# A change to a kernel

A Trainium2 kernel in raw Bass. Each change is traced through the code before it is run; then its result is given, and at the end why.

## The inputs

From the reference program:

~~~python
kernel_name = 'mk_gps_d1_gnn_r8_b9fd58'
~~~

The reference program's inputs, by name, type and shape:

~~~text
x: float32 [1250, 512]
src: int32 [20000]
dst: int32 [20000]
edge_attr_8: float32 [20000, 8]
L0_gnn_Wq: float32 [512, 512]
L0_gnn_bq: float32 [512]
L0_gnn_Wk: float32 [512, 512]
L0_gnn_bk: float32 [512]
L0_gnn_Wv: float32 [512, 512]
L0_gnn_bv: float32 [512]
L0_gnn_Wo: float32 [512, 512]
L0_gnn_bo: float32 [512]
L0_mix_w_qkv: float32 [1536, 512]
L0_mix_w_out: float32 [512, 512]
L0_mix_gamma: float32 [512]
L0_ffn_Wg: float32 [512, 8]
L0_ffn_W1: float32 [8, 512, 1024]
L0_ffn_b1: float32 [8, 1024]
L0_ffn_W2: float32 [8, 1024, 512]
L0_ffn_b2: float32 [8, 512]
~~~

## The kernel

This version passes the check below. Parts that the changes do not touch are left out, as marked.

~~~python
import numpy as np
import concourse.bass as bass
from concourse import mybir
from contextlib import ExitStack
F32, BF16, I32 = mybir.dt.float32, mybir.dt.bfloat16, mybir.dt.int32
F32R = mybir.dt.float32r
ALU, ACT, AX = mybir.AluOpType, mybir.ActivationFunctionType, mybir.AxisListType
P = 128
N, D = 1250, 512
HEADS, DK = 8, 64
E = 20000
NT = (N + P - 1) // P
NPAD = NT * P
LAST = N - (NT - 1) * P
KC = D // P
EPS = 1e-5
EP = 125
ET = E // EP
EG = 4
GROUPS = ET // EG
# ... lines 21 to 26 stand in the diff
ROWS = N + E // S
RT = (ROWS + P - 1) // P
MG = (RT + 3) // 4
REC = 2 + HEADS
BIG = 1e30
NOBODY = 1e6
NONODE = 4096.0
YW = DK + 1
NE, HID = 8, 1024
HC = HID // P
TOPK = 2
XT = (TOPK * N + NE * (P - 1) + NE) // P
# ... lines 39 to 41 left out
class Steps:
    def __init__(self, eng, sem):
        self.eng, self.sem, self.done, self.base, self.k = eng, sem, 0, None, 0
    def link(self, ins):
        ins.then_inc(self.sem, 1)
        self.k += 1
        self.eng.wait_ge(self.sem, self.k + (self.done if self.base is None else self.base))
# ... lines 49 to 56 left out
def gps_layer(nc, x, src, dst, edge_attr, Wq, bq, Wk, bk, Wv, bv, Wo, bo, w_qkv, w_out, gamma,
              Wg, W1, b1, W2, b2, out):
    ctx = ExitStack()
    with ctx:
        base = ((nc.sbuf_base + 63) // 64) * 64
        def at(name, kb, shape, dt=F32):
            return place(name, shape, dt, base + int(kb * KB))
# ... lines 64 to 67 left out
        def sem(name):
            return ctx.enter_context(nc.semaphore(name))
# ... lines 70 to 85 left out
        bias_q = at("bias_q", 6, [P, D])
        bias_k = at("bias_k", 8, [P, D])
        bias_v = at("bias_v", 10, [P, D])
# ... lines 89 to 94 left out
        before = at("before", 97, [P, 2, EG, P], BF16)
# ... lines 96 to 104 left out
        onehot_loT = at("onehot_loT", 128, [P, ET, P], BF16)
        onehot_hi = at("onehot_hi", 168, [P, ET, NT], BF16)
# ... lines 107 to 109 left out
        first_b = at("first_b", 191.5, [P, ET, 2, NT], BF16)
# ... lines 111 to 114 left out
        parts = at("parts", 174, [P, ET, 2])
# ... lines 116 to 128 left out
        XNT = at("XNT", 36, [P, KC, NPAD])
        Wqkv = at("Wqkv", 56, [P, 3, KC, D])
        send = [at(f"send{j}", 80 + 2 * j, [P, D]) for j in range(2)]
        xn = [at(f"xn{j}", 84 + 2 * j, [P, D]) for j in range(2)]
        XNs = at("XNs", 88, [P, KC, P])
        raw = at("raw", 56, [P, 12, D])
# ... lines 135 to 156 left out
        table = at("table", 6, [P, RT, S, REC])
        YR = at("YR", 44, [P, RT, HEADS, YW])
# ... lines 159 to 161 left out
        logit = at("logit", 145.125, [P, KVB, S, HEADS])
        prob = at("prob", 145.625, [P, KVB, S, HEADS])
        rowmax = at("rowmax", 143.5625, [P, RT, HEADS])
        rowfloor = at("rowfloor", 146.125, [P, HEADS])
        idx = [at(f"idx{b}", 13.6875 + 0.03125 * b, [P, S + 1], I32) for b in range(KVB)]
        nodes8 = at("nodes8", 202, [P, RT, HEADS])
        LT = at("LT", 148, [HEADS, RT * P])
        seg = at("seg", 173.25, [HEADS, RT * P + 1])
        nodes_c = at("nodes_c", 198.4375, [HEADS, 4 * P + 1])
        node_off = at("node_off", 205.5, [P, RT])
        Mrow = at("Mrow", 202, [P, RT, HEADS])
        onehot_n = at("onehot_n", 148, [P, 4, 2 * P])
        Y = at("Y", 176, [P, NT + 1, HEADS, YW])
        yden = at("yden", 202, [P, NT, HEADS])
# ... lines 176 to 179 left out
        hn = at("hn", 72, [P, NT, D])
# ... lines 181 to 183 left out
        rl, rp, rt, both, pos_e, before_t, total_t, upto_t = (
            at(n, 189 + 0.375 * i, [P, NT, NE]) for i, n in enumerate(
                ["rl", "rp", "rt", "both", "pos_e", "before_t", "total_t", "upto_t"]))
# ... lines 187 to 190 left out
        pos_i = at("pos_i", 193.75, [P, TOPK, NT], I32)
# ... lines 192 to 202 left out
        W1_s = at("W1_s", 124, [P, 2, 2, KC * HID], F32R)
        W2_s = at("W2_s", 60, [P, 2, 2, HC * D], F32R)
# ... lines 205 to 209 left out
        back = at("back", 36, [P, 4, D])
        psum = ctx.enter_context(nc.psum_tensor("psum", [P, 8, 512], F32))
        bank = [psum[:, i, :] for i in range(8)]
        def bf(b):
            return bank[b][:, 0:256].bitcast(BF16)
        sent_h = nc.dram_tensor("tokens_by_expert", [XT * P, D], F32, kind="Internal").ap()
        got_y = nc.dram_tensor("expert_rows", [XT * P, D], F32, kind="Internal").ap()
        q_dram = nc.dram_tensor("q_rows", [NPAD, D], F32, kind="Internal").ap()
        x_dram = nc.dram_tensor("residual", [NPAD, D], F32, kind="Internal").ap()
        kv_dram = nc.dram_tensor("kv_rows", [NPAD, 2 * D], F32, kind="Internal").ap()
        table_d = nc.dram_tensor("sorted_edges", [RT * P * S, REC], F32, kind="Internal").ap()
        names = """consts edges_in pad_ready x_in empty_ready empty_out onehot_lo_ready loT_psum loT_ready
            same_psum before_ready counts_psum counts_ready first_ready rowcount_ready prefix_psum
            found_psum places_ready staged dve gp xn_ready tr_psum tr_done unit_psum send_ready
# ... lines 224 to 234 stand in the diff
        gath = [sem(f"gathered{j}") for j in range(KVB)]
        sent = [sem(f"sent{j}") for j in range(2)]
        hrow_in = [sem(f"hrow_in{j}") for j in range(2)]
        y_out = [sem(f"y_out{j}") for j in range(2)]
# ... lines 239 to 245 stand in the diff
            assert GROUPS == TURN * NT
            for g in range(TURN):
                step(g, 0, g, max(0, 2 - g), 0)
            with eng.Fori(1, NT - 1) as n:
# ... lines 250 to 256 left out
        def _(sp):
# ... lines 258 to 261 left out
            sp.dma_start(src_i[0:EP, :], src.rearrange("(p t) -> p t", t=ET)).then_inc(q.edges_in, 16)
            sp.dma_start(dst_i[0:EP, :], dst.rearrange("(p t) -> p t", t=ET)).then_inc(q.edges_in, 16)
            sp.dma_start(att[0:EP, :], edge_attr.rearrange("(p t) h -> p (t h)", t=ET)).then_inc(q.edges_in, 16)
            for i, w in enumerate((Wq, Wk, Wv)):
                sp.dma_start(Wqkv[:, i, :, :], w.rearrange("(k p) d -> p k d", p=P)).then_inc(wts["wqkv"], 16)
            def row(to, b, arrived):
                sp.dma_start(to[:, :], b.rearrange("(a d) -> a d", a=1).broadcast_to([P, D])).then_inc(arrived, 16)
            for t, b in ((bias_q, bq), (bias_k, bk), (bias_v, bv), (bias_o, bo)):
                row(t, b, wts["bias"])
            sp.wait_ge(q.empty_ready, 1)
            sp.dma_start(table_d.rearrange("(p r) c -> p (r c)", p=P), empty[:, :, :]).then_inc(q.empty_out, 16)
            sp.wait_ge(q.zero_ready, 1)
# ... lines 274 to 286 stand in the diff
                sp.wait_ge(scat[j], 16 * (ET // 2))
            sp.dma_start(table[:, :, :, :], table_d.rearrange("(t p s) c -> p t (s c)", p=P, s=S)
                         .rearrange("p t (s c) -> p t s c", s=S)).then_inc(wts["table"], 16)
            for i in range(NT):
                sp.wait_ge(q.x_done, i + 1)
# ... lines 292 to 295 left out
            sp.dma_start(Wo_s[:, :, :], Wo.rearrange("(k p) d -> p k d", p=P)).then_inc(wts["wo"], 16)
            def load_up(e):
                sp.dma_start(W1_s[:, (e + 1) % 2, 1, :].bitcast(F32).rearrange("p (k h) -> p k h", k=KC),
                             W1[e, :, :].rearrange("(k p) h -> p k h", p=P)).then_inc(w1_in[e % 2], 16)
            def load_down(e):
                sp.dma_start(W2_s[:, (e + 1) % 2, 1, :].bitcast(F32).rearrange("p (k d) -> p k d", k=HC),
                             W2[e, :, :].rearrange("(k p) d -> p k d", p=P)).then_inc(w2_in[e % 2], 16)
# ... lines 303 to 310 left out
            sp.dma_start(Wg_s[:, :, :], Wg.rearrange("(k p) e -> p k e", p=P)).then_inc(wts["wg"], 16)
            sp.wait_ge(q.owners_ready, 1)
            for e in range(2):
                load_bias(b2_s, b2, e, b2_in)
            sp.wait_ge(q.tokens_sent, 16 * NT * TOPK)
            load_down(1)
            for e in range(2, NE):
                last = sp.value_load(tile_end_i[0:1, e - 2:e - 1], min_val=1, max_val=XT)
                sp.wait_ge(q.hid_psum, last)
                load_up(e)
                sp.wait_ge(q.hid_biased, last)
                load_bias(b1_s, b1, e, b1_in)
                sp.wait_ge(q.ye_psum, last)
                load_down(e)
                sp.wait_ge(q.ye_ready, last + 2)
                load_bias(b2_s, b2, e, b2_in)
            for i in range(NT):
                sp.wait_ge(q.combined, TOPK * (i + 1))
# ... lines 329 to 331 left out
        def _(gp):
# ... lines 333 to 361 left out
            gp.memset(empty[:, :, 2:REC], -BIG).then_inc(q.empty_ready, 1)
            gp.wait_ge(q.places_ready, 1)
            gp.wait_ge(q.empty_out, 16)
            def scatter(n, b, left):
# ... lines 366 to 369 left out
                gp.tensor_copy(stage_r[b][:, :, :], records[:, bass.ds(n * SG, SG), :]).then_inc(q.staged, 1)
                gp.wait_ge(q.staged, n + 1)
                apart(gp)
                for j in range(SG):
                    gp.indirect_dma_start(table_d, bass.IndirectOffsetOnAxis(ap=stage_i[b][0:EP, j:j + 1], axis=0),
                                          stage_r[b][0:EP, j, :], None,
                                          bounds_check=RT * P * S - 1, oob_is_err=False).then_inc(scat[b], 16)
# ... lines 377 to 385 left out
                gp.wait_ge(q.kv_zero, b + 1)
# ... lines 387 to 394 stand in the diff
                gp.wait_ge(q.idx_ready, t + 1)
                apart(gp)
                gp.indirect_dma_start(QG[b][:, :], None, q_dram,
                                      bass.IndirectOffsetOnAxis(ap=idx[b][:, S:S + 1], axis=0),
                                      bounds_check=N - 1, oob_is_err=False).then_inc(gath[b], 16)
                for s in range(S):
                    gp.indirect_dma_start(KV[b][:, s, :], None, kv_dram,
                                          bass.IndirectOffsetOnAxis(ap=idx[b][:, s:s + 1], axis=0),
                                          bounds_check=N - 1, oob_is_err=False).then_inc(gath[b], 16)
# ... lines 404 to 408 left out
            with gp.Fori(0, (RT - KVB) // KVB) as n:
# ... lines 410 to 412 left out
                    gather(n * KVB + u + KVB, u)
            for t in range(RT // KVB * KVB, RT):
                gp.wait_ge(q.y_psum, t - KVB + 1)
                gather(t, t % KVB)
            gp.wait_ge(q.w_exp, 1)
            with gp.Fori(0, RT) as t:
# ... lines 419 to 450 stand in the diff
                    gp.wait_ge(q.combined, m - 3)
                gp.indirect_dma_start(back[:, m % 4, :], None, got_y, bass.IndirectOffsetOnAxis(ap=pos_i[:, k, i:i + 1], axis=0),
                                      bounds_check=XT * P - 1, oob_is_err=False).then_inc(back_in[m % 4], 16)
        @block.scalar
        def _(act):
            act.wait_ge(q.consts, 1)
            act.wait_ge(q.var_ready, 1)
            act.activation(rstd[:, :], mv[:, :, 1], ACT.Sqrt, bias=eps_c[:, :]).then_inc(q.std_ready, 1)
            def transposed(g, to):
                act.wait_ge(q.tr_psum, g + 1)
                act.copy(to, bank[g % 2][:, :].rearrange("p (a b) -> p a b", a=KC)).then_inc(q.tr_done, 1)
            for i in range(NT):
                transposed(i, XNT[:, :, i * P:(i + 1) * P])
            act.wait_ge(q.tr_done, NT)
            act.copy(XNs[:, :, :], XNT[:, :, 0:P]).then_inc(q.xs_ready, 1)
            def sort_act(g, n, u, first, last):
                if not last:
                    act.wait_ge(q.loT_psum, g + 1)
# ... lines 469 to 475 stand in the diff
                    act.wait_ge(q.counts_psum, g - 1)
                    apart(act)
                    bk = bank[4 + u % 2]
                    act.copy(count[:, bass.ds((g - 2) * EG, EG), :], bk[:, 0:EG * NT].rearrange("p (a b) -> p a b", a=EG))
                    act.copy(within[:, bass.ds((g - 2) * EG, EG), :],
# ... lines 481 to 488 stand in the diff
            for g in range(12):
                transposed(NT + 4 + g, mixT[:, :, g * P:(g + 1) * P])
            for i in range(NT):
                act.wait_ge(q.q_sub, i + 1)
                act.activation(qs[i % 2][:, :], qs[i % 2][:, :], ACT.Exp).then_inc(q.q_exp, 1)
                if i >= 1:
                    act.wait_ge(q.qt_psum, i)
                    act.copy(QT[:, :, (i - 1) * P:i * P], bank[(i - 1) % 2][:, :].rearrange("p (a b) -> p a b", a=KC)).then_inc(q.qt_done, 1)
            act.wait_ge(q.qt_psum, NT)
            act.copy(QT[:, :, (NT - 1) * P:NPAD], bank[(NT - 1) % 2][:, :].rearrange("p (a b) -> p a b", a=KC)).then_inc(q.qt_done, 1)
# ... lines 499 to 503 left out
            for i in range(NT):
                act.wait_ge(q.ke_psum, i + 1)
                act.copy(KE[0:rows_of(i), i, :], bank[i % 2][0:rows_of(i), :]).then_inc(q.ke_done, 1)
            for i in range(NT):
                act.wait_ge(q.mixvar_ready, i + 1)
                act.activation(rstd[:, i:i + 1], mv[:, i, 1:2], ACT.Sqrt, bias=eps_c[:, :]).then_inc(q.mixstd_ready, 1)
            act.wait_ge(q.x_done, NT)
            act.nop().then_inc(q.y_copied, KVB)
# ... lines 512 to 520 left out
            def copy_rows(t, b):
                act.wait_ge(q.y_psum, t + 1)
                apart(act)
                act.copy(YR[:, bass.ds(t, 1), :, 0:DK],
                         bank[b][:, :].rearrange("p (a h d) -> p a h d", a=1, h=HEADS)).then_inc(q.y_copied, 1)
            exp_rows(0, 0)
            with act.Fori(0, RT // KVB) as n:
# ... lines 528 to 530 left out
            copy_rows(RT - 1, (RT - 1) % KVB)
            for g in range(MG):
# ... lines 533 to 538 stand in the diff
                act.wait_ge(q.yt_psum, i + 1)
                act.copy(YT[:, :, i * P:(i + 1) * P], bank[i % 2][:, :].rearrange("p (a b) -> p a b", a=KC)).then_inc(q.yt_done, 1)
            act.wait_ge(q.var_ready, 2)
            act.activation(rstd[:, :], mv[:, :, 1], ACT.Sqrt, bias=eps_c[:, :]).then_inc(q.std_ready, 1)
            for i in range(NT):
                act.wait_ge(q.ht_psum, i + 1)
                act.copy(HT[:, :, i * P:(i + 1) * P], bank[i % 2][:, :].rearrange("p (a b) -> p a b", a=KC)).then_inc(q.ht_done, 1)
# ... lines 546 to 555 left out
            def tokens_high(i, b, more=True):
# ... lines 557 to 560 left out
                act.copy(hTt[:, b, 0, :, :], bank[0][:, :].rearrange("p (a b) -> p a b", a=KC)).then_inc(q.th_high, 1)
            def hidden(i, b):
# ... lines 563 to 565 left out
                act.copy(hidT[:, 0, :, :], psum[:, 3:5, :].rearrange("p a (c n) -> p (a c) n", c=4)).then_inc(q.hidT_high, 1)
            act.wait_ge(q.tokens_sent, 16 * NT * TOPK)
# ... lines 568 to 584 left out
        def _(pe):
# ... lines 586 to 596 left out
            pe.wait_ge(wts["wqkv"], 48)
            def sort_pe(g, n, u, first, last):
                if not last:
                    pe.wait_ge(q.onehot_lo_ready, g + 1)
                    for c in range(EG):
                        mm = nc.tensor.transpose(bf(u % 2)[:, c * P:(c + 1) * P], onehot_lo[:, u, c, :], identb[:, :])
                    mm.then_inc(q.loT_psum, 1)
# ... lines 604 to 612 stand in the diff
                    if not isinstance(g, int) or g >= 4:
                        pe.wait_ge(q.counts_ready, g - 3)
# ... lines 615 to 655 stand in the diff
                if u >= 2:
                    pe.wait_ge(q.lin_done, u - 1)
                for c in range(KC):
                    mm = nc.tensor.matmul(bank[2 + u % 2][:, :], XNT[:, c, i * P:(i + 1) * P], w_of(c), start=c == 0, stop=c == KC - 1)
# ... lines 660 to 709 left out
            pe.wait_ge(q.x_done, NT)
# ... lines 711 to 723 left out
            pe.wait_ge(q.nodes_ready, 1)
            pe.wait_ge(q.y_copied, RT + KVB)
            for g in range(MG):
                if g >= 2:
                    pe.wait_ge(q.lt_done, g - 1)
                    pe.wait_ge(q.seg_chunk, g - 1)
                ts = range(4 * g, min(RT, 4 * g + 4))
                for t in ts:
                    nc.tensor.transpose(bank[g % 2][0:HEADS, (t % 4) * P:(t % 4 + 1) * P], rowmax[:, t, :], ident[:, :])
                for t in ts:
                    mm = nc.tensor.transpose(bank[2 + g % 2][0:HEADS, (t % 4) * P:(t % 4 + 1) * P], nodes8[:, t, :], ident[:, :])
                mm.then_inc(q.lt_psum, 1)
            pe.wait_ge(q.m_scan, 1)
# ... lines 737 to 755 stand in the diff
                if i >= 2:
                    pe.wait_ge(q.yt_done, i - 1)
# ... lines 758 to 760 left out
            pe.wait_ge(wts["wo"], 16)
# ... lines 762 to 768 left out
            for i in range(NT):
                pe.wait_ge(q.h_ready, i + 1)
                if i >= 2:
                    pe.wait_ge(q.ht_done, i - 1)
                for c in range(KC):
                    mm = nc.tensor.transpose(bank[i % 2][:, c * P:(c + 1) * P], hn[:, i, c * P:(c + 1) * P], ident[:, :])
                mm.then_inc(q.ht_psum, 1)
            pe.wait_ge(wts["wg"], 16)
            pe.wait_ge(q.wo_done, NT)
            pe.wait_ge(q.ht_done, NT)
# ... lines 779 to 782 left out
            pe.wait_ge(q.both_ready, 1)
            nc.tensor.matmul(bank[3][:, 0:NT * NE], low_f[:, :], both[:, :, :].rearrange("p t e -> p (t e)"), start=True, stop=True)
            nc.tensor.matmul(bank[4][:, 0:NT * NE], ones_f[:, :], both[:, :, :].rearrange("p t e -> p (t e)"), start=True, stop=True).then_inc(q.ranks_psum, 1)
            pe.wait_ge(q.owners_ready, 1)
# ... lines 787 to 842 left out
        def _(dve):
# ... lines 844 to 851 left out
            dve.nop().then_inc(q.var_ready, 1)
            dve.wait_ge(q.std_ready, 1)
            v.link(V_.reciprocal(rstd[:, :], rstd[:, :]))
            for i in range(NT):
                if i >= 2:
                    dve.wait_ge(q.tr_psum, i - 1)
                V_.tensor_scalar(xn[i % 2][:, :], X[:, i, :], mv[:, i, 0:1], rstd[:, i:i + 1], ALU.subtract, ALU.mult).then_inc(q.xn_ready, 1)
# ... lines 859 to 864 left out
            v.link(V_.tensor_tensor(onehot_hi[:, :, :], iota10[:, :].unsqueeze(1).broadcast_to([P, ET, NT]),
                                    hi_b[:, :].unsqueeze(2).broadcast_to([P, ET, NT]), ALU.is_equal))
            V_.tensor_copy(records[:, :, 0], dst_i[:, :])
# ... lines 868 to 877 stand in the diff
                        dve.wait_ge(q.counts_psum, g - 3)
                    V_.tensor_tensor(onehot_lo[:, u, :, :], iotab[:, :].unsqueeze(1).broadcast_to([P, EG, P]),
                                     lo_b[:, bass.ds(g * EG, EG)].unsqueeze(2).broadcast_to([P, EG, P]), ALU.is_equal).then_inc(q.onehot_lo_ready, 1)
                if not first:
                    dve.wait_ge(q.same_psum, g - 1)
                    if not isinstance(g, int) or g >= 4:
# ... lines 884 to 890 stand in the diff
            dve.wait_ge(q.counts_ready, ET // EG)
# ... lines 892 to 894 left out
            dve.wait_ge(q.dve, v.done + v.k)
            v.link(V_.tensor_scalar(deg[:, :], upto[:, ET - 1, :], float(S - 1), None, ALU.add))
            v.link(V_.tensor_copy(deg_i[:, :], deg[:, :]))
# ... lines 898 to 903 stand in the diff
            v.link(V_.tensor_copy(tot[:, :], bank[3][:, NT:2 * NT]))
            v.link(V_.tensor_tensor_scan(blk0[:, :], tot[:, :], zeros_r[:, 0:NT], 0.0, ALU.add, ALU.add))
            v.link(V_.tensor_tensor(blk0[:, :], blk0[:, :], tot[:, :], ALU.subtract))
            v.link(V_.tensor_tensor(start4[:, :], rows_in[:, :], blk0[:, :], ALU.add))
# ... lines 908 to 918 stand in the diff
                v.enter(n, 4)
                for b in range(2):
                    g = n * 2 + b
                    dve.wait_ge(q.found_psum, g + 1)
                    v.link(V_.tensor_tensor(found[:, :, :, :], bank[6 + b][:, 0:LG * 2 * NT].rearrange("p (a b c) -> p a b c", a=LG, b=2),
                                            onehot_hi[:, bass.ds(g * LG, LG), :].unsqueeze(2).broadcast_to([P, LG, 2, NT]), ALU.mult))
                    v.link(V_.tensor_reduce(parts[:, bass.ds(g * LG, LG), :], found[:, :, :, :], AX.X, ALU.add))
                    dve.nop().then_inc(q.parts_ready, 1)
            v.leave(ET // LG // 2)
            dve.wait_ge(q.parts_ready, ET // LG)
            v.link(V_.scalar_tensor_tensor(place_f[:, :], parts[:, :, 0], 256.0, parts[:, :, 1], ALU.mult, ALU.add))
            v.link(V_.tensor_tensor(place_f[:, :], place_f[:, :], ranks[:, :], ALU.add))
# ... lines 931 to 936 stand in the diff
            v.link(V_.tensor_scalar(block_f[:, :], block_f[:, :], -1.0, None, ALU.add))
            v.link(V_.tensor_scalar(nodebase[:, :], block_f[:, :], float(P), None, ALU.mult))
            v.link(V_.tensor_copy(block_i[:, :], block_f[:, :]))
            def q_finish(i):
# ... lines 941 to 945 left out
                V_.tensor_tensor(t, t, qrec[:, :].unsqueeze(2).broadcast_to([P, HEADS, DK]), ALU.mult).then_inc(q.q_ready, 1)
            for i in range(NT):
# ... lines 948 to 954 left out
                dve.nop().then_inc(q.lin_done, 1)
                dve.nop().then_inc(q.q_sub, 1)
                q_finish(i)
            for c in range(KC):
# ... lines 959 to 963 left out
                dve.nop().then_inc(q.kmax_ready, 1)
# ... lines 965 to 976 left out
            dve.nop().then_inc(q.ctx_ready, 1)
# ... lines 978 to 981 left out
            def mix_finish(i):
# ... lines 983 to 989 left out
                dve.wait_ge(q.x_done, i + 1)
# ... lines 991 to 998 left out
            dve.wait_ge(wts["table"], 16)
# ... lines 1000 to 1003 left out
            def logits(t, b):
# ... lines 1005 to 1011 left out
                V_.tensor_tensor(lg, lg, rowfloor[:, :].unsqueeze(1).broadcast_to([P, S, HEADS]), ALU.subtract).then_inc(q.logit_ready, 1)
            def weigh(t, b):
                dve.wait_ge(q.prob_ready, t + 1)
                p, val = prob[:, b, :, :], KV[b][:, :, D:2 * D].rearrange("p s (h d) -> p s h d", h=HEADS)
                V_.tensor_tensor(val[:, 0:SD], val[:, 0:SD], p[:, 0:SD].unsqueeze(3).broadcast_to([P, SD, HEADS, DK]), ALU.mult).then_inc(q.pv_ready, 1)
# ... lines 1017 to 1029 left out
            dve.wait_ge(q.den_ready, RT)
            v.link(V_.tensor_copy(nodes8[:, :, :], table[:, :, 0, 1:2].broadcast_to([P, RT, HEADS])))
# ... lines 1032 to 1047 stand in the diff
            dve.wait_ge(q.m_back, 1)
            v.link(V_.tensor_scalar(Mrow[:, :, :], bank[4][:, 0:RT * HEADS].rearrange("p (t h) -> p t h", h=HEADS), -BIG / 10, None, ALU.max))
            V_.tensor_tensor(rowmax[:, :, :], rowmax[:, :, :], Mrow[:, :, :], ALU.subtract).then_inc(q.w_ready, 1)
            v.link(V_.memset(Y[:, :, :, :], 0.0))
            dve.wait_ge(q.w_exp, 1)
            dve.nop().then_inc(q.merged, 2)
            def node_onehot(t, j):
                V_.tensor_scalar(onehot_n[:, j, :], iota256[:, :], node_off[:, bass.ds(t, 1)], None, ALU.is_equal).then_inc(q.onehot_n_ready, 1)
# ... lines 1056 to 1077 left out
            for i in range(NT):
                V_.tensor_tensor(YN[:, i, :].rearrange("p (h d) -> p h d", h=HEADS), Y[:, i, :, 0:DK],
                                 yden[:, i, :].unsqueeze(2).broadcast_to([P, HEADS, DK]), ALU.mult).then_inc(q.yn_ready, 1)
# ... lines 1081 to 1116 left out
            V_.tensor_tensor(both[:, :, :], both[:, :, :], over(valid), ALU.mult).then_inc(q.both_ready, 1)
            v.link(V_.tensor_tensor(picked[:, :, :, :], pick[:, :, :, :], rp[:, :, :].unsqueeze(1).broadcast_to([P, TOPK, NT, NE]), ALU.mult))
            v.link(V_.tensor_reduce(gate[:, :, :], picked[:, :, :, :], AX.X, ALU.add))
            dve.wait_ge(q.ranks_psum, 1)
# ... lines 1121 to 1144 left out
            v.link(V_.tensor_scalar(owner_f[:, :], owner_f[:, :], NE - 1.0, None, ALU.min))
            v.link(V_.tensor_copy(owner_i[:, :], owner_f[:, :]))
            v.link(V_.tensor_scalar(owner_slot[:, :], owner_i[:, :], 1, None, ALU.bitwise_and))
            v.link(V_.tensor_scalar(owner_slot[:, :], owner_slot[:, :], 0, None, ALU.is_equal))
# ... lines 1149 to 1154 stand in the diff
                V_.tensor_tensor(hTt[:, b, 1, :, :], bank[0][:, :].rearrange("p (a b) -> p a b", a=KC), hTt[:, b, 0, :, :].bitcast(F32),
                                 ALU.subtract).then_inc(q.th_ready, 1)
            def hidden_bias(i, b):
                slot = dve.value_load(owner_slot[0:1, bass.ds(i, 1)], min_val=0, max_val=1)
                dve.wait_ge(q.hid_psum, i + 1)
                V_.tensor_tensor(hid[:, b, :], psum[:, 1:3, :].rearrange("p a n -> p (a n)"),
                                 b1_s[:, bass.ds(slot, 1), :].rearrange("p a n -> p (a n)"), ALU.add).then_inc(q.hid_biased, 1)
# ... lines 1162 to 1220 left out
~~~

## The check

Each version is built for the chip and then run in the instruction-level simulator with its race detector on. The run must end, and the outputs must be finite and agree with the reference within bounds. A version can fail by a data race, a semaphore race, a deadlock, NaN or inf, wrong values, a read of memory that it has not written, or a refusal by the build. The simulator fills memory that was never written with NaN and refuses most reads of bytes that still belong to an earlier tile.

## Change 1, to the kernel above

~~~diff
--- before.py
+++ after.py
@@ -21,6 +21,7 @@
 TURN = 4
 KVB = 4
 SD = 2
+VA = 5
 SG = 10
 LG = 16
 S = 4
@@ -224,11 +225,11 @@
             kt_psum kmax_ready kt_exp ke_psum ke_done q_sub q_exp q_ready qt_psum qt_done ctx_psum
             ctx_ready m_psum m_ready mix_psum mix_copied mixvar_ready mixstd_ready var_ready
             std_ready kv_zero idx_ready pv_act logit_ready prob_ready pv_ready y_psum y_copied lt_psum
-            lt_done nodes_ready seg_chunk m_back m_scan w_ready w_exp onehot_n_ready yr_scaled
+            lt_done nodes_ready seg_chunk seg_scaled m_back m_scan w_ready w_exp onehot_n_ready yr_scaled
             merge_psum merged yn_ready yt_psum yt_done wo_psum wo_done x_away x_back xs_ready
             lin_psum lin_done zero_ready zero_out den_ready parts_ready weights_split th_high hidT_high tokens_sent
             th_psum th_ready hid_psum hid_biased hid_ready hidT_psum hidT_ready ye_psum ye_ready
-            owners_ready both_ready ranks_psum combined back_zero x_done h_ready ht_psum ht_done
+            owners_ready both_ready ranks_psum combined  x_done h_ready ht_psum ht_done
             r_psum r_ready r_exp out_done records_ready act_passed pool_passed""".split()
         q = {n: sem(n) for n in names}
         scat = [sem(f"scattered{j}") for j in range(2)]
@@ -239,7 +240,7 @@
         w1_in, w2_in, b1_in, b2_in, cast = (
             [sem(f"{n}{j}") for j in range(2)] for n in ("w1_in", "w2_in", "b1_in", "b2_in", "high_parts"))
         back_in = [sem(f"back_in{j}") for j in range(4)]
-        wts = {n: sem("in_" + n) for n in ("wqkv", "raw", "rawo", "bias", "gamma", "table", "wo", "wg")}
+        wts = {n: sem("in_" + n) for n in ("wqkv", "raw", "raw2", "rawo", "bias", "gamma", "table", "wo", "wg")}
         q = type("Semaphores", (), q)
         block = ctx.enter_context(nc.Block())
         def in_turns(eng, step):
@@ -274,13 +275,16 @@
             sp.dma_start(sent_h.rearrange("(t p) d -> p t d", p=P), zero_rows[:, :].unsqueeze(1).broadcast_to([P, XT, D])).then_inc(q.zero_out, 16)
             sp.wait_ge(q.empty_out, 16)
             sp.dma_start(raw_o[:, :, :], w_out.rearrange("(g p) d -> p g d", p=P)).then_inc(wts["rawo"], 16)
+            q_rows, kv_rows = (d.rearrange("(t p) d -> p t d", p=P) for d in (q_dram, kv_dram))
             with sp.Fori(0, NT) as n:
-                for u in range(3):
-                    rows = (q_dram if u == 0 else kv_dram).rearrange("(t p) d -> p t d", p=P)[:, bass.ds(n, 1), :] \
-                        .rearrange("p a d -> p (a d)")
-                    sp.wait_ge(q.send_ready, n * 3 + u + 1)
-                    sp.dma_start(rows if u == 0 else rows[:, (u - 1) * D:u * D], send[u % 2][:, :]).then_inc(sent[u % 2], 16)
-            sp.dma_start(raw[:, :, :], w_qkv.rearrange("(g p) d -> p g d", p=P)).then_inc(wts["raw"], 16)
+                for u, rows in enumerate((q_rows, kv_rows[:, :, 0:D])):
+                    sp.wait_ge(q.send_ready, n * 2 + u + 1)
+                    sp.dma_start(rows[:, bass.ds(n, 1), :].rearrange("p a d -> p (a d)"), send[u][:, :]).then_inc(sent[u], 16)
+            sp.dma_start(raw[:, 0:8, :], w_qkv[0:8 * P, :].rearrange("(g p) d -> p g d", p=P)).then_inc(wts["raw"], 16)
+            for i in range(NT):
+                sp.wait_ge(q.send_ready, 2 * NT + i + 1)
+                sp.dma_start(kv_rows[:, i, D:2 * D], send[i % 2][:, :]).then_inc(sent[i % 2], 16)
+            sp.dma_start(raw[:, 8:12, :], w_qkv[8 * P:12 * P, :].rearrange("(g p) d -> p g d", p=P)).then_inc(wts["raw2"], 16)
             sp.wait_ge(q.places_ready, 1)
             row(gamma_b, gamma, wts["gamma"])
             for j in range(2):
@@ -387,8 +391,8 @@
             for b in range(KVB - 1):
                 clear(b)
             gp.wait_ge(wts["table"], 16)
-            gp.wait_ge(sent[0], 16 * 2 * NT)
-            gp.wait_ge(sent[1], 16 * NT)
+            for j in range(2):
+                gp.wait_ge(sent[j], 16 * 3 * NT // 2)
             def gather(t, b):
                 gp.tensor_copy(idx[b][:, 0:S], table[:, bass.ds(t, 1), :, 0].rearrange("p a s -> p (a s)"))
                 gp.tensor_copy(idx[b][:, S:S + 1], table[:, bass.ds(t, 1), 0, 1]).then_inc(q.idx_ready, 1)
@@ -419,32 +423,32 @@
                 y = YR[:, bass.ds(t, 1), :, :].rearrange("p a h d -> p (a h) d")
                 gp.tensor_tensor(y, y, rowmax[:, bass.ds(t, 1), :].rearrange("p a h -> p (a h)").unsqueeze(2)
                                  .broadcast_to([P, HEADS, YW]), ALU.mult).then_inc(q.yr_scaled, 1)
-            gp.wait_ge(q.owners_ready, 1)
-            for i in range(NT):
-                for k in range(TOPK):
-                    gp.indirect_dma_start(sent_h, bass.IndirectOffsetOnAxis(ap=pos_i[:, k, i:i + 1], axis=0), hn[:, i, :], None,
-                                          bounds_check=XT * P - 1, oob_is_err=False).then_inc(q.tokens_sent, 16)
-            def split(e, n, parts, width):
-                b, half = (e + 1) % 2, width // 2
+            def split_weights(e, n):
+                b, parts, half = (e + 1) % 2, (W1_s, W2_s)[n], KC * HID // 2
+                if e >= 2 or n == 0:
+                    gp.wait_ge((b1_in, b2_in)[n][e % 2], 16 * (e // 2 + 1))
+                gp.wait_ge((w1_in, w2_in)[n][e % 2], 16 * (e // 2 + 1))
                 for j in range(2):
                     o = slice(j * half, (j + 1) * half)
                     gp.dma_start(parts[:, b, 0, o], parts[:, b, 1, o].bitcast(F32)).then_inc(cast[j], 16)
                 for j in range(2):
                     o = slice(j * half, (j + 1) * half)
-                    gp.wait_ge(cast[j], 16 * (n + 1))
+                    gp.wait_ge(cast[j], 16 * (2 * e + n + 1))
                     i = gp.tensor_tensor(parts[:, b, 1, o], parts[:, b, 1, o].bitcast(F32), parts[:, b, 0, o].bitcast(F32), ALU.subtract)
                 i.then_inc(q.weights_split, 1)
-            for e in range(NE):
-                gp.wait_ge(b1_in[e % 2], 16 * (e // 2 + 1))
-                gp.wait_ge(w1_in[e % 2], 16 * (e // 2 + 1))
-                split(e, 2 * e, W1_s, KC * HID)
-                gp.wait_ge(b2_in[e % 2], 16 * (e // 2 + 1))
-                gp.wait_ge(w2_in[e % 2], 16 * (e // 2 + 1))
-                split(e, 2 * e + 1, W2_s, HC * D)
+            for e, n in ((0, 0), (0, 1), (1, 0)):
+                split_weights(e, n)
+            gp.wait_ge(q.owners_ready, 1)
+            for i in range(NT):
+                for k in range(TOPK):
+                    gp.indirect_dma_start(sent_h, bass.IndirectOffsetOnAxis(ap=pos_i[:, k, i:i + 1], axis=0), hn[:, i, :], None,
+                                          bounds_check=XT * P - 1, oob_is_err=False).then_inc(q.tokens_sent, 16)
+            split_weights(1, 1)
+            for e in range(2, NE):
+                for n in range(2):
+                    split_weights(e, n)
             gp.wait_ge(y_out[0], 16 * ((XT + 1) // 2))
             gp.wait_ge(y_out[1], 16 * (XT // 2))
-            gp.memset(back[:, :, :], 0.0).then_inc(q.back_zero, 1)
-            gp.wait_ge(q.back_zero, 1)
             for m in range(NT * TOPK):
                 i, k = divmod(m, TOPK)
                 if m >= 4:
@@ -469,7 +473,7 @@
                     apart(act)
                     act.copy(onehot_loT[:, bass.ds(g * EG, EG), :], bf(u % 2).rearrange("p (a b) -> p a b", a=EG)).then_inc(q.loT_ready, 1)
                 if not last and u == 3 and not (isinstance(n, int) and n == NT - 1):
-                    act.wait_ge(q.unit_psum, n * 3 + 3)
+                    act.wait_ge(q.unit_psum, n * 2 + 2)
                     apart(act)
                     act.copy(XNs[:, :, :], XNT[:, :, bass.ds(n * P + P, P)]).then_inc(q.xs_ready, 1)
                 if not first:
@@ -481,8 +485,8 @@
                              bk[:, EG * NT:2 * EG * NT].rearrange("p (a b) -> p a b", a=EG)).then_inc(q.counts_ready, 1)
             in_turns(act, sort_act)
             act.wait_ge(q.rowcount_ready, 1)
-            act.wait_ge(sent[0], 16 * 2 * NT)
-            act.wait_ge(sent[1], 16 * NT)
+            for j in range(2):
+                act.wait_ge(sent[j], 16 * 3 * NT // 2)
             act.wait_ge(q.zero_out, 16)
             for g in range(4):
                 transposed(NT + g, WoT[:, :, g * P:(g + 1) * P])
@@ -533,6 +537,9 @@
                 w = min(4 * P, RT * P - 4 * P * g)
                 act.wait_ge(q.lt_psum, g + 1)
                 act.copy(LT[:, 4 * P * g:4 * P * g + w], bank[g % 2][0:HEADS, 0:w]).then_inc(q.lt_done, 1)
+                act.wait_ge(q.seg_chunk, g + 1)
+                a = seg[:, 4 * P * g:4 * P * g + w]
+                act.activation(a, a, ACT.Copy, scale=-BIG).then_inc(q.seg_scaled, 1)
             act.wait_ge(q.w_ready, 1)
             act.activation(rowmax[:, :, :], rowmax[:, :, :], ACT.Exp).then_inc(q.w_exp, 1)
             for i in range(NT):
@@ -604,9 +611,8 @@
                 if first != 2 and last != 2:
                     pe.wait_ge(q.loT_ready, g)
                     for c in range(EG):
-                        t = bass.ds((g - 1) * EG + c, 1)
-                        mm = nc.tensor.matmul(bank[2 + (u - 1) % 2][:, c * P:(c + 1) * P], onehot_loT[:, t, :].rearrange("p a b -> p (a b)"),
-                                              onehot_loT[:, t, :].rearrange("p a b -> p (a b)"), start=True, stop=True)
+                        low = onehot_loT.rearrange("p (g c) b -> p g c b", c=EG)[:, bass.ds(g - 1, 1), c, :].rearrange("p a b -> p (a b)")
+                        mm = nc.tensor.matmul(bank[2 + (u - 1) % 2][:, c * P:(c + 1) * P], low, low, start=True, stop=True)
                     mm.then_inc(q.same_psum, 1)
                 if not first:
                     pe.wait_ge(q.before_ready, g - 1)
@@ -615,41 +621,55 @@
                     for lhs, off in ((onehot_lo[:, (u - 2) % TURN, :, :], 0), (before[:, u % 2, :, :], EG)):
                         for c in range(EG):
                             mm = nc.tensor.matmul(bank[4 + u % 2][:, (off + c) * NT:(off + c + 1) * NT], lhs[:, c, :],
-                                                  onehot_hi[:, bass.ds((g - 2) * EG + c, 1), :].rearrange("p a b -> p (a b)"),
+                                                  onehot_hi.rearrange("p (g c) b -> p g c b", c=EG)[:, bass.ds(g - 2, 1), c, :]
+                                                  .rearrange("p a b -> p (a b)"),
                                                   start=True, stop=True)
                     mm.then_inc(q.counts_psum, 1)
-                if u < 3 and not last:
+                if u < 2 and not last:
                     if u == 0:
                         pe.wait_ge(q.xs_ready, n + 1)
-                    if u == 0 and not (isinstance(n, int) and n == 0):
-                        pe.wait_ge(q.send_ready, n * 3)
-                    if u == 2:
-                        pe.wait_ge(q.send_ready, n * 3 + 1)
+                        if not isinstance(n, int) or n > 0:
+                            pe.wait_ge(q.send_ready, n * 2)
                     for c in range(KC):
-                        mm = nc.tensor.matmul(bank[6 + u % 2][:, :], XNs[:, c, :], Wqkv[:, u, c, :], start=c == 0, stop=c == KC - 1)
+                        mm = nc.tensor.matmul(bank[6 + u][:, :], XNs[:, c, :], Wqkv[:, u, c, :], start=c == 0, stop=c == KC - 1)
                     mm.then_inc(q.unit_psum, 1)
             in_turns(pe, sort_pe)
+            pe.wait_ge(q.counts_ready, GROUPS)
+            def values(i):
+                if i >= 2:
+                    pe.wait_ge(q.send_ready, 2 * NT + i - 1)
+                for c in range(KC):
+                    mm = nc.tensor.matmul(bank[4 + i % 2][:, :], XNT[:, c, i * P:(i + 1) * P], Wqkv[:, 2, c, :], start=c == 0, stop=c == KC - 1)
+                mm.then_inc(q.unit_psum, 1)
+            values(0)
             pe.wait_ge(q.rowcount_ready, 1)
             nc.tensor.matmul(bank[3][:, 0:NT], low_f[:, :], rows_f[:, :], start=True, stop=True)
             nc.tensor.matmul(bank[3][:, NT:2 * NT], ones_f[:, :], rows_f[:, :], start=True, stop=True).then_inc(q.prefix_psum, 1)
+            for i in range(1, VA):
+                values(i)
+            pe.wait_ge(q.first_ready, 1)
+            pe.wait_ge(q.send_ready, 2 * NT)
+            def look_up(g, b):
+                for c in range(LG):
+                    mm = nc.tensor.matmul(bank[6 + b][:, c * 2 * NT:(c + 1) * 2 * NT],
+                                          onehot_loT[:, g * LG + c, :],
+                                          first_b[:, g * LG + c, :, :].rearrange("p a b -> p (a b)"),
+                                          start=True, stop=True)
+                mm.then_inc(q.found_psum, 1)
+            look_up(0, 0)
+            look_up(1, 1)
+            for g in range(2, ET // LG):
+                pe.wait_ge(q.parts_ready, g - 1)
+                look_up(g, g % 2)
+            for i in range(VA, NT):
+                values(i)
             pe.wait_ge(wts["rawo"], 16)
             for g in range(4):
                 transpose_tile(NT + g, raw_o[:, g, :])
-            pe.wait_ge(q.first_ready, 1)
-            def look_up(g, b):
-                for c in range(LG):
-                    mm = nc.tensor.matmul(bank[6 + b][:, c * 2 * NT:(c + 1) * 2 * NT],
-                                          onehot_loT[:, bass.ds(g * LG + c, 1), :].rearrange("p a b -> p (a b)"),
-                                          first_b[:, bass.ds(g * LG + c, 1), :, :].rearrange("p a b c -> p (a b c)"), start=True, stop=True)
-                mm.then_inc(q.found_psum, 1)
-            look_up(0, 0)
-            look_up(1, 1)
-            with pe.Fori(0, ET // LG // 2 - 1) as n:
-                for b in range(2):
-                    pe.wait_ge(q.parts_ready, n * 2 + b + 1)
-                    look_up(n * 2 + b + 2, b)
             pe.wait_ge(wts["raw"], 16)
             for g in range(12):
+                if g == 8:
+                    pe.wait_ge(wts["raw2"], 16)
                 transpose_tile(NT + 4 + g, raw[:, g, :])
             pe.wait_ge(q.tr_done, NT + 16)
             def project(u, i, w_of):
@@ -737,19 +757,20 @@
             for t in range(RT):
                 mm = nc.tensor.transpose(bank[4][:, t * HEADS:(t + 1) * HEADS], LT[:, t * P:(t + 1) * P], ident[0:HEADS, 0:HEADS])
             mm.then_inc(q.m_back, 1)
-            def merge(t, j):
+            def merge(t, j, n=None):
+                rows = YR[:, t:t + 1] if n is None else YR[:, 0:RT // 4 * 4].rearrange("p (n j) h d -> p n j h d", j=4)[:, bass.ds(n, 1), j]
                 pe.wait_ge(q.onehot_n_ready, t + 1)
                 pe.wait_ge(q.yr_scaled, t + 1)
                 pe.wait_ge(q.merged, t + 1)
                 for b in range(2):
                     for h in range(2):
                         mm = nc.tensor.matmul(bank[4 * (j % 2) + 2 * b + h][:, 0:4 * YW], onehot_n[:, j, b * P:(b + 1) * P],
-                                              YR[:, bass.ds(t, 1), 4 * h:4 * h + 4, :].rearrange("p a h d -> p (a h d)"),
+                                              rows[:, :, 4 * h:4 * h + 4, :].rearrange("p a h d -> p (a h d)"),
                                               start=True, stop=True)
                 mm.then_inc(q.merge_psum, 1)
             with pe.Fori(0, RT // 4) as n:
                 for j in range(4):
-                    merge(n * 4 + j, j)
+                    merge(n * 4 + j, j, n)
             merge(RT - 1, 0)
             for i in range(NT):
                 pe.wait_ge(q.yn_ready, i + 1)
@@ -868,10 +889,14 @@
             V_.tensor_copy(records[:, :, 1], src_i[:, :])
             V_.tensor_copy(records[:, :, 2:REC], att[:, :].rearrange("p (t h) -> p t h", h=HEADS)).then_inc(q.records_ready, 1)
             def send_rows(n, u):
-                dve.wait_ge(q.unit_psum, n * 3 + u + 1)
-                if not (isinstance(n, int) and n == 0 and u < 2):
-                    dve.wait_ge(sent[u % 2], (n * 32, n * 16, n * 32 + 16)[u])
-                V_.tensor_tensor(send[u % 2][:, :], bank[6 + u % 2][:, :], (bias_q, bias_k, bias_v)[u][:, :], ALU.add).then_inc(q.send_ready, 1)
+                dve.wait_ge(q.unit_psum, n * 2 + u + 1)
+                if not isinstance(n, int) or n > 0:
+                    dve.wait_ge(sent[u], n * 16)
+                V_.tensor_tensor(send[u][:, :], bank[6 + u][:, :], (bias_q, bias_k)[u][:, :], ALU.add).then_inc(q.send_ready, 1)
+            def send_values(i):
+                dve.wait_ge(q.unit_psum, 2 * NT + i + 1)
+                dve.wait_ge(sent[i % 2], 16 * (NT + i // 2))
+                V_.tensor_tensor(send[i % 2][:, :], bank[4 + i % 2][:, :], bias_v[:, :], ALU.add).then_inc(q.send_ready, 1)
             def sort_dve(g, n, u, first, last):
                 if not last:
                     if not isinstance(g, int) or g >= TURN:
@@ -884,7 +909,7 @@
                         dve.wait_ge(q.counts_psum, g - 3)
                     V_.tensor_tensor(before[:, u % 2, :, :], bank[2 + u % 2].rearrange("p (a b) -> p a b", a=EG),
                                      lowb[:, :].unsqueeze(1).broadcast_to([P, EG, P]), ALU.mult).then_inc(q.before_ready, 1)
-                if u > 0 and not last:
+                if u in (1, 2) and not last:
                     send_rows(n, u - 1)
             dve.wait_ge(wts["bias"], 64)
             in_turns(dve, sort_dve)
@@ -898,6 +923,7 @@
             v.link(V_.tensor_scalar(deg_i[:, :], deg_i[:, :], S.bit_length() - 1, None, ALU.logical_shift_right))
             v.link(V_.tensor_copy(deg[:, :], deg_i[:, :]))
             V_.tensor_scalar(rows_f[:, :], deg[:, :], 1.0, None, ALU.max).then_inc(q.rowcount_ready, 1)
+            send_values(0)
             v.link(V_.tensor_tensor(first_f[:, :, :], upto[:, :, :], count[:, :, :], ALU.subtract))
             dve.wait_ge(q.prefix_psum, 1)
             v.link(V_.tensor_copy(rows_in[:, :], bank[3][:, 0:NT]))
@@ -908,11 +934,15 @@
             v.link(V_.tensor_scalar(start4[:, :], start4[:, :], float(S), None, ALU.mult))
             v.link(V_.tensor_tensor(first_f[:, :, :], first_f[:, :, :], start4[:, :].unsqueeze(1).broadcast_to([P, ET, NT]), ALU.add))
             v.link(V_.tensor_copy(first_i[:, :, :], first_f[:, :, :]))
+            send_values(1)
             v.link(V_.tensor_scalar(halves_i[:, :, :], first_i[:, :, :], 8, None, ALU.logical_shift_right))
             v.link(V_.tensor_copy(first_b[:, :, 0, :], halves_i[:, :, :]))
+            send_values(2)
             v.link(V_.tensor_scalar(halves_i[:, :, :], first_i[:, :, :], 255, None, ALU.bitwise_and))
             v.link(V_.tensor_copy(first_b[:, :, 1, :], halves_i[:, :, :]))
             dve.nop().then_inc(q.first_ready, 1)
+            for i in range(3, VA):
+                send_values(i)
             v.link(V_.tensor_tensor(within[:, :, :], within[:, :, :], onehot_hi[:, :, :], ALU.mult))
             v.link(V_.tensor_reduce(ranks[:, :], within[:, :, :], AX.X, ALU.add))
             with dve.Fori(0, ET // LG // 2) as n:
@@ -931,6 +961,8 @@
             dve.wait_ge(q.records_ready, 1)
             v.link(V_.tensor_copy(place_i[:, :], place_f[:, :]))
             dve.nop().then_inc(q.places_ready, 1)
+            for i in range(VA, NT):
+                send_values(i)
             v.link(V_.tensor_tensor(cmp_b[:, :, :], blk0[:, :].unsqueeze(1).broadcast_to([P, RT, NT]),
                                     tile0[:, :].unsqueeze(2).broadcast_to([P, RT, NT]), ALU.is_le))
             v.link(V_.tensor_reduce(block_f[:, :], cmp_b[:, :, :], AX.X, ALU.add))
@@ -1032,16 +1064,19 @@
             v.link(V_.tensor_tensor(node_off[:, :], table[:, :, 0, 1], nodebase[:, :], ALU.subtract))
             dve.nop().then_inc(q.nodes_ready, 1)
             dve.wait_ge(q.y_psum, RT)
-            V_.memset(seg[:, RT * P:RT * P + 1], -BIG)
             v.link(V_.memset(nodes_c[:, 0:1], -1.0))
             for g in range(MG):
                 w = min(4 * P, RT * P - 4 * P * g)
                 dve.wait_ge(q.lt_psum, g + 1)
-                V_.tensor_copy(nodes_c[:, 1:w + 1], bank[2 + g % 2][0:HEADS, 0:w]).then_inc(q.seg_chunk, 1)
-                dve.wait_ge(q.seg_chunk, g + 1)
-                v.link(V_.tensor_tensor(seg[:, 4 * P * g:4 * P * g + w], nodes_c[:, 1:w + 1], nodes_c[:, 0:w], ALU.not_equal))
-                v.link(V_.tensor_scalar(seg[:, 4 * P * g:4 * P * g + w], seg[:, 4 * P * g:4 * P * g + w], -BIG, None, ALU.mult))
-                v.link(V_.tensor_copy(nodes_c[:, 0:1], nodes_c[:, w:w + 1]))
+                here = bank[2 + g % 2][0:HEADS, 0:w]
+                V_.tensor_tensor(seg[:, 4 * P * g + 1:4 * P * g + w], here[:, 1:w], here[:, 0:w - 1], ALU.not_equal)
+                v.link(V_.tensor_tensor(seg[:, 4 * P * g:4 * P * g + 1], here[:, 0:1], nodes_c[:, 0:1], ALU.not_equal))
+                v.link(V_.tensor_copy(nodes_c[:, 0:1], here[:, w - 1:w]))
+                dve.nop().then_inc(q.seg_chunk, 1)
+            dve.wait_ge(q.seg_scaled, MG)
+            V_.memset(seg[:, RT * P:RT * P + 1], -BIG).then_inc(q.dve, 1)
+            v.k += 1
+            dve.wait_ge(q.dve, v.done + v.k)
             dve.wait_ge(q.lt_done, MG)
             v.link(V_.tensor_tensor_scan(LT[:, :], seg[:, 0:RT * P], LT[:, :], -BIG, ALU.add, ALU.max))
             V_.tensor_tensor_scan(LT[:, ::-1], seg[:, 1:RT * P + 1][:, ::-1], LT[:, ::-1], -BIG, ALU.add, ALU.max).then_inc(q.m_scan, 1)
@@ -1149,6 +1184,8 @@
             v.link(V_.tensor_scalar(owner_f[:, :], owner_f[:, :], 2.0, 1.0, ALU.mult, ALU.add))
             v.link(V_.tensor_copy(owner_need[:, :], owner_f[:, :]))
             dve.nop().then_inc(q.owners_ready, 1)
+            for j in range(2):
+                dve.wait_ge(b2_in[j], 16)
             dve.nop().then_inc(q.ye_ready, 2)
             def tokens_low(i, b):
                 dve.wait_ge(q.th_high, i + 1)
~~~

### Trace

1. Hunks in order.
- `VA = 5`. Semaphores gain `seg_scaled` and `raw2`, and `back_zero` goes.
- SP: q and k rows go out in the loop and v rows after it. `raw` is loaded in two parts.
- Pool: `sent` totals change, `split_weights` partly moves ahead of the token scatter, and the `back` memset goes.
- ACT: `unit_psum` wait is `n*2+2`, `sent` totals change, and `seg` is scaled per chunk.
- PE: operand slices are rewritten. `values(i)` uses banks 4/5, and `look_up` (banks 6/7) precedes the raw transposes. `merge` slices `YR` differently.
- DVE: `send_rows` handles two units and `send_values` is added. `seg` is built straight from PSUM. `b2_in` waits are added.

2. Constants: NT=10, ET=160, GROUPS=40, ROWS=6250, RT=49, MG=13. `send_ready` reaches 20 for q/k and 30 after values. Each `sent` gets 10+5=15 DMAs, or 240; the waits ask `16*3*NT//2`=240. These agree.

3. Reuse of `send`. DVE waits `sent[u] >= n*16` before row n, so n=1 needs 16 and n=9 needs 144. `send_values(0)` waits 160, value 2 waits 176 and value 9 waits `16*14`=224. Only one DMA per semaphore is in flight, so partial completions of two DMAs cannot meet a wait.

4. Banks 6/7 in the sort. PE at u=0 waits `send_ready >= n*2`, so both earlier results have been read. DVE sends at u=1 and u=2, after `unit_psum` 2n+1 and 2n+2. ACT overwrites `XNs` at u=3 after `unit_psum >= 2n+2`, when both units' matmuls have read it. At n=9 no copy is made.

5. Does `values(0)` collide with counts in bank 4? `pe.wait_ge(q.counts_ready, GROUPS)` asks for the ACT copies of all 40 groups. Value 2 waits `send_ready` 21, value 4 waits 23 and value 9 waits 28. Each is the send that emptied the same bank.

6. Deadlock at the prefix? DVE increments `rowcount_ready`, then sends value 0, which PE issued earlier. DVE then waits `prefix_psum`, which PE issues after `rowcount_ready`. Value 4 on PE needs send 2, which DVE performs before `first_ready`. PE waits `first_ready` only after value 4. Sends 3 and 4 need nothing later. Value 5 waits 24, which is send 3. Value 9 waits for send 7, which needs `unit_psum` from value 7. No cycle appears.

7. Lookups: g=2 waits `parts_ready` 1 and g=9 waits 8. Banks 6/7 were read by `send_ready >= 20`. A group is 16*20=320 fp32, inside a bank.

8. Raw against `Wqkv`. `Wqkv` occupies 56..80 KB in three 8 KB parts, with v at 72..80. `raw[:, 0:8]` is 56..72, loaded after `send_ready` 20. `raw[:, 8:12]` is 72..80, loaded after 30. PE waits `raw2` at transpose 8. `bias_v` at 10..12 KB is later covered by `table`, whose DMA follows all value sends in SP program order and their waits.

9. Slices. `onehot_loT` regrouped by EG=4 with `ds(g-1,1), c` names index 4(g-1)+c as before. The `YR` view covers rows 0..47, and row 48 goes through `YR[:, t:t+1]`. Partition is still dim 0 throughout.

10. Pool order. Splits (0,0), (0,1), (1,0), (1,1) use cast counts 1, 2, 3, 4, matching `2*e+n+1`. Does (1,1) wait on a load that waits for tokens? `load_down(1)` follows `tokens_sent`, and (1,1) is placed after the scatters. The other three loads precede the Wg load. Their guards are left out. Early part-0 writes cover 156..172, 92..108 and 124..140 KB, none in `hn` (72..92). Some other tenants there are not printed, so this remains open.

11. `b2_in`: DVE waits 16 on each after `owners_ready`, and SP loads both after `owners_ready`. This closes the read of `b2_s` that Pool's removed waits had covered. For e>=2, n=1 keeps its `b2_in` wait.

12. `back` without memset. Only the last tile has padding rows that may be skipped, at m=18 and 19, slots 2 and 3. Those slots were filled in all rows by m=14 and 15, if full tiles always have in-bounds places (computation not printed). The `y_out` waits that ordered the memset now order the DMAs directly.

13. Seg handshake. For chunk g DVE writes `seg`, its linked operations complete, and the nop raises `seg_chunk`. ACT waits g+1 and scales the same chunk in place while DVE writes the next one, disjoint. PE chunk g waits `lt_done` and `seg_chunk` g-1, covering banks 0/1 and 2/3. The scan waits `seg_scaled` 13, and the end element is written and waited on before it. At g=12, w=128. `seg` ends near 197.75 KB, below `nodes_c` at 198.4375.

14. Operands of the new compare: `here = bank[2 + g % 2][0:HEADS, 0:w]`, then `V_.tensor_tensor(seg[...], here[:, 1:w], here[:, 0:w - 1], ALU.not_equal)`. Both tensor inputs are PSUM. Is that legal for VectorE? The Trainium skill's page "PSUM — Partial Sum Buffer" states that a VectorE instruction may take at most one tensor input from PSUM, and that with two, trn2 reads the second as zeros without an error. The removed code copied to `nodes_c` in SBUF first. The boundary element compares one PSUM input with SBUF `nodes_c`, which is fine.

15. Effect under that rule. The compare becomes node != 0, so nearly every position holds 1 and is scaled to -1e30. The segmented max in `LT` no longer spreads across the several rows of one node. For nearly every used row `Mrow` becomes the row's own maximum, so `rowmax - Mrow` is 0 and its merge weight is 1. Rows of a high-degree node were exponentiated against different maxima, so their merged softmax is wrong but finite. This happens in all 13 chunks on every schedule.

16. Weighing: the counts and bank handovers close. The Pool move rests partly on unseen guards and is only a possibility. The double PSUM input is certain in the code. Whether the builder refuses it or the simulator permits it is not shown; the stated behaviour is silent zeros, so wrong values are the forecast, with a refusal or a pass as the alternatives.

Verdict before the run: it gives wrong values (chance of passing: 41 in 100).

### Result

The version was refused by the build.

~~~text
AssertionError: tensor_tensor: in0 and in1 cannot both be in PSUM; an instruction reads at most one non-scalar input from PSUM (copy one to SBUF first)
  line 1255, in kernel: gps_layer(nc, *args)
  line 863, in gps_layer: @block.vector
  line 1072, in _: V_.tensor_tensor(seg[:, 4 * P * g + 1:4 * P * g + w], here[:, 1:w], here[:, 0:w - 1], ALU.not_equal)
~~~

## Trying a fix

Step 14 found this: line 1072's in0 and in1 are `here[:, 1:w]` and `here[:, 0:w - 1]`, both in PSUM. The build refuses that instead of giving step 15's zeros. The repair needs an SBUF copy of each chunk; `nodes_c` has its 4 * P + 1 columns.

~~~diff
--- before.py
+++ after.py
@@ -1069,8 +1069,7 @@
                 w = min(4 * P, RT * P - 4 * P * g)
                 dve.wait_ge(q.lt_psum, g + 1)
-                here = bank[2 + g % 2][0:HEADS, 0:w]
-                V_.tensor_tensor(seg[:, 4 * P * g + 1:4 * P * g + w], here[:, 1:w], here[:, 0:w - 1], ALU.not_equal)
-                v.link(V_.tensor_tensor(seg[:, 4 * P * g:4 * P * g + 1], here[:, 0:1], nodes_c[:, 0:1], ALU.not_equal))
-                v.link(V_.tensor_copy(nodes_c[:, 0:1], here[:, w - 1:w]))
+                v.link(V_.tensor_copy(nodes_c[:, 1:w + 1], bank[2 + g % 2][0:HEADS, 0:w]))
+                v.link(V_.tensor_tensor(seg[:, 4 * P * g:4 * P * g + w], nodes_c[:, 1:w + 1], nodes_c[:, 0:w], ALU.not_equal))
+                v.link(V_.tensor_copy(nodes_c[:, 0:1], nodes_c[:, w:w + 1]))
                 dve.nop().then_inc(q.seg_chunk, 1)
             dve.wait_ge(q.seg_scaled, MG)
~~~

Both compare inputs now lie in SBUF, and column 0 of `nodes_c` carries the boundary. Each of the three operations is linked, so `seg_chunk` still rises after the bank is read and `seg` is written, and ACT keeps the scaling. `nodes_c` ends near 200.44 KB, below 202. The remaining risk is a fault the refusal hid: the rest of the DVE program was not yet built, and the early weight splits rest on guards not printed. A pass is more likely than not. Chance of passing: 76 in 100.

The patched version passed the check.

The run confirms that the double PSUM read was the only thing that stopped this check; the patched version was not run on a chip. The patch cures the fault and keeps ACT's scaling. It gives up the compare straight from PSUM and brings back one chunk copy on DVE. Copying only the shifted operand's source and leaving in0 in the bank would also meet the message, but no run tested that. The early weight splits passed but were not tested alone.

## Why change 1 failed

The deciding rule is that an instruction reads at most one non-scalar input from PSUM. The message states it, and it is the limit that step 14 took from the Trainium skill's page "PSUM — Partial Sum Buffer". It is enforced while the instruction is being built, already for g=0, so no semaphore order matters. Before the change, `V_.tensor_copy(nodes_c[:, 1:w + 1], ...)` was the only read of the node rows' bank.

On a chip. The build refuses this version, so no program exists and nothing reaches a chip.

The trace in hindsight. Step 14 found the very instruction and the rule. The error lies in steps 15 and 16. Step 15 says that the wrong merge happens on every schedule, and step 16 left open whether the builder refuses the operands, then ranked wrong values first. That treated the skill page's account of the engine as the outcome of the check. The check lists "a refusal by the build" among the failures, and the build comes before any simulated value. The operands are static slices of `psum`, so their memory is known when the call is made. The printed code thus let the build refuse them, though the assertion itself was shown only by the message. The 41 per cent chance of passing was too high for a certain rule breach.

The value consequences in step 15 were not run. Step 10's open question about the earlier weight splits was only a possibility: the patched version keeps that order and passed.

To carry over. When a change makes a VectorE instruction read a bank directly, check the memory of all its tensor inputs; a `[P, 1]` pointer scalar does not count. If two are in PSUM, in the same bank or not, the rule is broken, outside the `MATCH_VALUE_LOAD` pairs whose inputs the page exempts, and for a `tensor_tensor` forecast a build refusal before reasoning about values.
